# First expert pass: input transposes and their copies out of PSUM issued one tile earlier than the down projections

A Trainium2 kernel in raw Bass, reviewed for correctness before it was run.

## The reference

~~~python
import numpy as np
import jax
import jax.numpy as jnp
def _softmax(x, axis=-1):
    return jax.nn.softmax(x, axis=axis)
def _gelu(x):
    return jax.nn.gelu(x, approximate=True)
def _silu(x):
    return jax.nn.silu(x)
def _sigmoid(x):
    return jax.nn.sigmoid(x)
def _layernorm(x, axis=-1, eps=1e-05):
    m = jnp.mean(x, axis=axis, keepdims=True)
    v = jnp.var(x, axis=axis, keepdims=True)
    return (x - m) / jnp.sqrt(v + eps)
def _scatter_add(tgt, idx, src, axis=0):
    return tgt.at[idx].add(src)
def _segment_sum(src, seg, n):
    return jax.ops.segment_sum(src, seg, n)
kernel_name = 'mk_macaron_d1_jaxref_r8_b66e17'
def setup_inputs(seed: int=0):
    np.random.seed(seed)
    _w = jnp.asarray
    def _L0_attn_setup():
        import jax, jax.numpy as jnp
        import numpy as np
        D_MODEL, N_HEADS, D_FF = (128, 16, 512)
        SCALE = 0.1
        NUM_BITS = 8
        LEVELS = 1 << NUM_BITS
        HALF = LEVELS // 2
        MAX_EXP = 4
        EPS = 1e-05
        def pow2_weight(key, shape, max_exp=MAX_EXP):
            k1, k2 = jax.random.split(key)
            sign = jax.random.randint(k1, shape, -1, 2).astype(jnp.float32)
            e = jax.random.randint(k2, shape, max_exp, max_exp + 4).astype(jnp.float32)
            return sign * jnp.exp2(-e)
        def _layernorm(x, g, b):
            mu = jnp.mean(x, axis=-1, keepdims=True)
            var = jnp.var(x, axis=-1, keepdims=True)
            return (x - mu) * jax.lax.rsqrt(var + EPS) * g + b
        def _lookup_act(x):
            grid = (jnp.arange(LEVELS, dtype=jnp.float32) - HALF) * SCALE
            table = jax.nn.gelu(grid)
            idx = jnp.clip(jnp.round(x / SCALE).astype(jnp.int32) + HALF, 0, LEVELS - 1)
            return table[idx]
        def _linear_attention(x, wq, wk, wv, wo):
            B, S, D = x.shape
            H, Dh = (N_HEADS, D // N_HEADS)
            q = (x @ wq).reshape(B, S, H, Dh)
            k = (x @ wk).reshape(B, S, H, Dh)
            v = (x @ wv).reshape(B, S, H, Dh)
            phi_q = jax.nn.elu(q) + 1.0
            phi_k = jax.nn.elu(k) + 1.0
            kv = jnp.einsum('bshd,bshe->bhde', phi_k, v)
            z = jnp.sum(phi_k, axis=1)
            num = jnp.einsum('bshd,bhde->bshe', phi_q, kv)
            den = jnp.einsum('bshd,bhd->bsh', phi_q, z)[..., None] + 1e-06
            out = (num / den).reshape(B, S, D)
            return out @ wo
        key = jax.random.key(seed)
        ks = jax.random.split(key, 8)
        x = jax.random.normal(ks[0], (4, 256, D_MODEL), dtype=jnp.float32)
        return {'x': x, 'ln1_g': jnp.ones((D_MODEL,), jnp.float32), 'ln1_b': jnp.zeros((D_MODEL,), jnp.float32), 'wq': pow2_weight(ks[1], (D_MODEL, D_MODEL)), 'wk': pow2_weight(ks[2], (D_MODEL, D_MODEL)), 'wv': pow2_weight(ks[3], (D_MODEL, D_MODEL)), 'wo': pow2_weight(ks[4], (D_MODEL, D_MODEL)), 'ln2_g': jnp.ones((D_MODEL,), jnp.float32), 'ln2_b': jnp.zeros((D_MODEL,), jnp.float32), 'w1': pow2_weight(ks[5], (D_MODEL, D_FF)), 'w2': pow2_weight(ks[6], (D_FF, D_MODEL))}
    _L0_attn_in = _L0_attn_setup()
    def _L0_ffn_setup():
        import jax, jax.numpy as jnp
        import numpy as np
        D_MODEL = 128
        D_FF = 512
        N_EXPERTS = 8
        INIT_SCALE = 0.1
        def _trunc_normal(key, shape, std):
            return std * jax.random.truncated_normal(key, -2.0, 2.0, shape, dtype=jnp.float32)
        key = jax.random.key(seed)
        ks = jax.random.split(key, 5)
        x = jax.random.normal(ks[0], (4, 128, D_MODEL), dtype=jnp.float32)
        router_W = _trunc_normal(ks[1], (D_MODEL, N_EXPERTS), INIT_SCALE / np.sqrt(D_MODEL))
        router_b = jnp.zeros((N_EXPERTS,), dtype=jnp.float32)
        W1 = _trunc_normal(ks[2], (N_EXPERTS, D_MODEL, D_FF), INIT_SCALE / np.sqrt(D_MODEL))
        b1 = jnp.zeros((N_EXPERTS, D_FF), dtype=jnp.float32)
        W2 = _trunc_normal(ks[3], (N_EXPERTS, D_FF, D_MODEL), INIT_SCALE / np.sqrt(D_FF))
        b2 = jnp.zeros((N_EXPERTS, D_MODEL), dtype=jnp.float32)
        return {'x': x, 'router_W': router_W, 'router_b': router_b, 'W1': W1, 'b1': b1, 'W2': W2, 'b2': b2}
    _L0_ffn_in = _L0_ffn_setup()
    _d = {'L0_attn_x': _L0_attn_in['x'], 'L0_attn_ln1_g': _L0_attn_in['ln1_g'], 'L0_attn_ln1_b': _L0_attn_in['ln1_b'], 'L0_attn_wq': _L0_attn_in['wq'], 'L0_attn_wk': _L0_attn_in['wk'], 'L0_attn_wv': _L0_attn_in['wv'], 'L0_attn_wo': _L0_attn_in['wo'], 'L0_attn_ln2_g': _L0_attn_in['ln2_g'], 'L0_attn_ln2_b': _L0_attn_in['ln2_b'], 'L0_attn_w1': _L0_attn_in['w1'], 'L0_attn_w2': _L0_attn_in['w2'], 'L0_ffn_router_W': _L0_ffn_in['router_W'], 'L0_ffn_router_b': _L0_ffn_in['router_b'], 'L0_ffn_W1': _L0_ffn_in['W1'], 'L0_ffn_b1': _L0_ffn_in['b1'], 'L0_ffn_W2': _L0_ffn_in['W2'], 'L0_ffn_b2': _L0_ffn_in['b2']}
    _x0 = _d['L0_attn_x']
    _d['L0_attn_x'] = jax.random.normal(jax.random.fold_in(jax.random.key(seed), 1), (4, 512, 128), dtype=_x0.dtype)
    del _x0
    return _d
def reference(L0_attn_x, L0_attn_ln1_g, L0_attn_ln1_b, L0_attn_wq, L0_attn_wk, L0_attn_wv, L0_attn_wo, L0_attn_ln2_g, L0_attn_ln2_b, L0_attn_w1, L0_attn_w2, L0_ffn_router_W, L0_ffn_router_b, L0_ffn_W1, L0_ffn_b1, L0_ffn_W2, L0_ffn_b2):
    def _L0_attn_ref(x, ln1_g, ln1_b, wq, wk, wv, wo, ln2_g, ln2_b, w1, w2):
        import jax, jax.numpy as jnp
        import numpy as np
        D_MODEL, N_HEADS, D_FF = (128, 16, 512)
        SCALE = 0.1
        NUM_BITS = 8
        LEVELS = 1 << NUM_BITS
        HALF = LEVELS // 2
        MAX_EXP = 4
        EPS = 1e-05
        def pow2_weight(key, shape, max_exp=MAX_EXP):
            k1, k2 = jax.random.split(key)
            sign = jax.random.randint(k1, shape, -1, 2).astype(jnp.float32)
            e = jax.random.randint(k2, shape, max_exp, max_exp + 4).astype(jnp.float32)
            return sign * jnp.exp2(-e)
        def _layernorm(x, g, b):
            mu = jnp.mean(x, axis=-1, keepdims=True)
            var = jnp.var(x, axis=-1, keepdims=True)
            return (x - mu) * jax.lax.rsqrt(var + EPS) * g + b
        def _lookup_act(x):
            grid = (jnp.arange(LEVELS, dtype=jnp.float32) - HALF) * SCALE
            table = jax.nn.gelu(grid)
            idx = jnp.clip(jnp.round(x / SCALE).astype(jnp.int32) + HALF, 0, LEVELS - 1)
            return table[idx]
        def _linear_attention(x, wq, wk, wv, wo):
            B, S, D = x.shape
            H, Dh = (N_HEADS, D // N_HEADS)
            q = (x @ wq).reshape(B, S, H, Dh)
            k = (x @ wk).reshape(B, S, H, Dh)
            v = (x @ wv).reshape(B, S, H, Dh)
            phi_q = jax.nn.elu(q) + 1.0
            phi_k = jax.nn.elu(k) + 1.0
            kv = jnp.einsum('bshd,bshe->bhde', phi_k, v)
            z = jnp.sum(phi_k, axis=1)
            num = jnp.einsum('bshd,bhde->bshe', phi_q, kv)
            den = jnp.einsum('bshd,bhd->bsh', phi_q, z)[..., None] + 1e-06
            out = (num / den).reshape(B, S, D)
            return out @ wo
        x = x + _linear_attention(_layernorm(x, ln1_g, ln1_b), wq, wk, wv, wo)
        h = _layernorm(x, ln2_g, ln2_b)
        x = x + _lookup_act(h @ w1) @ w2
        return x
    def _L0_ffn_ref(x, router_W, router_b, W1, b1, W2, b2):
        import jax, jax.numpy as jnp
        import numpy as np
        D_MODEL = 128
        D_FF = 512
        N_EXPERTS = 8
        INIT_SCALE = 0.1
        def _trunc_normal(key, shape, std):
            return std * jax.random.truncated_normal(key, -2.0, 2.0, shape, dtype=jnp.float32)
        logits = jnp.einsum('bsd,de->bse', x.astype(jnp.float32), router_W) + router_b
        probs = jax.nn.softmax(logits, axis=-1)
        top1 = jnp.argmax(probs, axis=-1)
        mask = jax.nn.one_hot(top1, N_EXPERTS, dtype=x.dtype)
        gates = mask * probs.astype(x.dtype)
        h = jax.nn.relu(jnp.einsum('bsd,edf->besf', x, W1) + b1[:, None, :])
        y = jnp.einsum('besf,efd->besd', h, W2) + b2[:, None, :]
        out = jnp.einsum('bse,besd->bsd', gates, y)
        return out
    x = L0_attn_x
    x = x + 0.5 * _L0_ffn_ref(_layernorm(x, axis=-1), L0_ffn_router_W, L0_ffn_router_b, L0_ffn_W1, L0_ffn_b1, L0_ffn_W2, L0_ffn_b2)
    x = x + _L0_attn_ref(_layernorm(x, axis=-1), L0_attn_ln1_g, L0_attn_ln1_b, L0_attn_wq, L0_attn_wk, L0_attn_wv, L0_attn_wo, L0_attn_ln2_g, L0_attn_ln2_b, L0_attn_w1, L0_attn_w2)
    x = x + 0.5 * _L0_ffn_ref(_layernorm(x, axis=-1), L0_ffn_router_W, L0_ffn_router_b, L0_ffn_W1, L0_ffn_b1, L0_ffn_W2, L0_ffn_b2)
    return x
_drawn_inputs = setup_inputs
def setup_inputs(seed=0):
    import zlib
    import numpy as np
    out = dict(_drawn_inputs(seed))
    spreads = {'L0_attn_ln1_g': (1.0, 0.6),
     'L0_attn_ln1_b': (0.0, 0.8),
     'L0_attn_ln2_g': (1.0, 0.6),
     'L0_attn_ln2_b': (0.0, 2.0),
     'L0_ffn_router_b': (0.0, 0.719),
     'L0_ffn_b1': (0.0, 0.8),
     'L0_ffn_b2': (0.0, 0.708)}
    factors = {'L0_attn_wq': 8.0,
     'L0_attn_wk': 8.0,
     'L0_attn_wv': 8.0,
     'L0_attn_wo': 8.0,
     'L0_ffn_router_W': 6.52,
     'L0_ffn_W1': 8.0,
     'L0_ffn_W2': 8.0}
    for name, (base, spread) in spreads.items():
        noise = np.random.default_rng([zlib.crc32(name.encode()), seed]).standard_normal(out[name].shape)
        drawn = base * np.exp(spread * noise) if base else spread * noise
        out[name] = jnp.asarray(drawn.astype(out[name].dtype))
    for name, factor in factors.items():
        out[name] = (out[name] * factor).astype(out[name].dtype)
    return out
~~~

## The kernel before

This version passed the check below.

Parts that the change does not touch are left out, as marked.

~~~python
import numpy as np
import concourse.bass as bass
from concourse import mybir
from contextlib import ExitStack
P = 128
D = 128
B = 4
S = 512
TOK = B * S
T = TOK // P
GT = S // P
NG = T // GT
NE = 8
F = 512
FC = F // P
H = 16
DH = D // H
LEVELS = 256
HALF = LEVELS // 2
NT = (TOK + NE * (P - 1)) // P
NV = NG * NE
TPE = TOK // P
TPE_BITS = TPE.bit_length() - 1
UPTO = [(S * (g + 1) + NE * (P - 1)) // P for g in range(NG)]
BACK = {17: (0, 1), 18: (2, 3), 20: (4, 5), 21: (6, 7)}
PICKED = 2 * GT
PARTS = 2
NV1 = PARTS * NE
SURE = (TOK - S - NE * (P - 1) + P - 1) // P
CODES = NE * TPE + 1
ALIGNED = 32
MEAN_AT, RSTD_AT, TOK_AT, LG_AT = D, D + 1, D + 2, D + 4
PW = LG_AT + NE
FILL = CODES * P * PW // P
UNROLL = 8
RING = 4
FIRST = 3
LEAD = 4
AHEAD = UNROLL + 2
UNPACED, STEP, PACED_BACK = 5, 1.53, 2
DEEP = 4
FILL_AT, FILL_PARTS = 10, 4
ROWS_BY_ACT = 4
ROWS_BY_POOL = 3
POOL_ROWS = 2
W2_BY_ACT = 3
H1_BY_POOL = 2
WARM_START, WARM_FRONT, WARM_ROUTE, WARM_GATHER, WARM_STEP, WARM_TAIL = 14, 6, 16, 14, 6, 10
EPS = 1e-5
MAGIC = 1.5 * 2.0 ** 23
W1_AT, B1_AT, B2_AT, W2_AT, EW = 0, F, F + FC, F + FC + D, F + FC + D + FC * D
CW = W2_AT
def bc(ap, shape):
    return ap.broadcast_to(list(shape))
def macaron_kernel(nc, x_d, g1_d, b1_d, wq_d, wk_d, wv_d, wo_d, g2_d, b2_d, w1_d, w2_d,
# ... lines 56 to 58 left out
    ALU, ACT, AX = mybir.AluOpType, mybir.ActivationFunctionType, mybir.AxisListType.X
    x_v = x_d.rearrange("b (p j) d -> p b j d", j=GT)
    xn_scr = nc.dram_tensor("xn_scratch", [TOK, D], f32, kind="Internal").ap()
    xn_scr_v = xn_scr.rearrange("(b p j) d -> p b j d", b=NG, j=GT)
    slot_scr = nc.dram_tensor("slot_scratch", [NT * P, D], f32, kind="Internal").ap()
    slot_scr_v = slot_scr.rearrange("(k p) d -> p k d", p=P)
    row_scr = nc.dram_tensor("row_scratch", [CODES * P, PW], f32, kind="Internal").ap()
# ... lines 66 to 69 left out
    with ctx:
        def sb(name, shape, dt=f32):
            return ctx.enter_context(nc.sbuf_tensor(name, shape, dt))
        def sem(name):
            return ctx.enter_context(nc.semaphore(name))
# ... lines 75 to 177 left out
        bank = [ctx.enter_context(nc.psum_tensor(f"bank{i}", [P, 512], f32)) for i in range(8)]
# ... lines 179 to 288 left out
        PICKS = [[(0, 2), (2, 2)], [(g, 1) for g in range(NG)]]
        def picks(m, g=NG - 1):
            return m * len(PICKS[0]) + 1 + [first + n > g for first, n in PICKS[m]].index(True)
        LN = [(kind, b) for kind in ("m0", "l", "m1") for b in range(B)]
        LN_AT = {k: i + 1 for i, k in enumerate(LN)}
# ... lines 294 to 299 left out
        def load_list(eng, table, most):
            return nc.values_load_multi_w_load_instructions(
                table, [eng.engine], min_val=0, max_val=most,
                skip_runtime_bounds_check_because="the engine that makes the table clamps all of it to this range")[1]
        def within(value, most):
            return nc.s_assert_within(value, min_val=0, max_val=most, skip_runtime_bounds_check_because=
                                      "codes are clamped to 0 to 128, and 128 is taken as 127")
        def expert_of(code):
            return within(within(code - (code >> (TPE_BITS + 3)), NE * TPE - 1) >> TPE_BITS, NE - 1)
# ... lines 309 to 312 left out
        def tiles_of(g):
            return UPTO[g] - (UPTO[g - 1] if g else 0)
        def load_w2(eng, experts):
            for e in experts:
                eng.dma_start(ew[:, e, W2_AT:EW].rearrange("p (c d) -> p c d", d=D),
                              ew2_d[e, :, :].rearrange("(c p) d -> p c d", p=P)).then_inc(w2_in, 16)
        def up_bank(k, c):
            return bank[6] if k + 1 == NT and c >= FC // 2 else bank[(2, 3, 7)[k % 3]]
        def ups_before_down(m, k):
            first = k + 2 if m == 0 and k > DEEP else k + 1
            return range(first, min(NT, k + (3 if m == 0 and k >= DEEP else 2)))
        def xn_bank(m, g):
            return 0 if m else g % 2
        def hidden_bank(c):
            return bank[(2, 3, 4, 1)[c]]
        def row_bank(b, j):
            return bank[(7, 6, 1, 3)[j]] if b + 1 == B else bank[6 + b % 2]
        def logits_bank(m, g):
            return 5 if m or g < 2 else 6
        block = ctx.enter_context(nc.Block(no_gpsimd_drain=True))
        @block.sync
# ... lines 334 to 396 left out
        def _(pool):
# ... lines 398 to 451 left out
            def normaliser(at):
                kind, n = LN[at]
                pool.wait_ge(stats_ready, at + 1)
                a, ts = at % 2, slice(n * GT, (n + 1) * GT)
                v = pay[:, ts, RSTD_AT:RSTD_AT + 1] if kind == "m1" else mv[:, ts, 1:2]
                g.tensor_scalar(vin[:, a, :, 0:1], v, 1.0, EPS, ALU.mult, ALU.add).then_inc(pool_chain, 1)
                chain[0] += 1
# ... lines 459 to 546 left out
            def second_rows(b):
                pool.wait_ge(rstd_ready, LN_AT["l", b])
                if b == 0:
                    pool.wait_ge(h1T_ps, 3)
                else:
                    pool.wait_ge(h2T_ps, b - 1)
                for t in range(b * GT, (b + 1) * GT):
# ... lines 554 to 556 left out
            def residuals(b):
                if b % 2 == 0:
                    pool.wait_ge(h2_by_pool, 1 + b // 2)
                else:
                    pool.wait_ge(h2_ready, 1 + b // 2)
                g.tensor_tensor(out=xi[:, b * GT:(b + 1) * GT, :], in0=xi[:, b * GT:(b + 1) * GT, :],
# ... lines 563 to 598 left out
            for b in range(1, B):
                ahead_of = GT // 2 if b + 1 < B else 1
                scatter_rows(b - 1, range(ahead_of))
                normaliser(LN_AT["m1", b] - 1)
# ... lines 603 to 606 left out
        def _(act):
            A = nc.scalar.activation
# ... lines 609 to 623 left out
            def experts(m):
                for k in range(NT):
# ... lines 626 to 628 left out
                    for c in range(FC):
                        if k + 1 == NT and c % 2 == 0:
                            act.wait_ge(last_ps, m * FC // 2 + 1 + c // 2)
                        last = A(hT[:, t.slot, c * P:(c + 1) * P], up_bank(k, c)[:, c * P:(c + 1) * P],
                                 ACT.Relu, scale=0.5 if m else 1.0, bias=ewc[t.ahead][:, B1_AT + c:B1_AT + c + 1])
                    last.then_inc(hT_ready, 1)
                    if m == 1:
# ... lines 636 to 660 left out
            def store_xn(g):
                if g == POOL_ROWS:
                    act.wait_ge(xn_by_pool, 1)
                else:
                    act.wait_ge(xn_ready, 1 + g - (g > POOL_ROWS))
                act.dma_start(xn_scr_v[:, g, :, :], xn[:, g * GT:(g + 1) * GT, :]).then_inc(xn_stored[g], 16)
# ... lines 667 to 782 left out
        def _(pe):
# ... lines 784 to 789 left out
            def turn_xn(m, g):
                if m == 0:
                    pe.wait_ge(x_in[g], 16)
                else:
                    pe.wait_ge(x3_ready, g + 1)
                    pe.wait_ge(h2T_ready, B)
                if g >= 2 - m:
                    pe.wait_ge(xnT_ready, m * NG + g - 1 + m)
                for j in range(GT):
                    t = g * GT + j
                    last = nc.tensor.transpose(bank[xn_bank(m, g)][:, j * P:(j + 1) * P],
                                               pay[:, t, 0:D] if m else x[:, t, :], ident[:, :])
                last.then_inc(xnT_ps, 1)
            def turn_last(j):
                pe.wait_ge(x3_ready, NG + j)
                if j == 0:
                    pe.wait_ge(xnT_ready, 2 * NG - 1)
                turned = nc.tensor.transpose(bank[0 if j < 2 else 4][:, j * P:(j + 1) * P],
                                             pay[:, T - GT + j, 0:D], ident[:, :])
                if j % 2 == 1:
# ... lines 810 to 818 left out
            def logits(m, g):
                pe.wait_ge(xnT_ready, m * NG + g + 1)
                pe.wait_ge(rwc_ready, 1)
                if m == 1 and g >= 1:
                    pe.wait_ge(pos_ready, g)
                at = 0 if m else g % 2 * GT
                for j in range(GT):
                    last = mm(bank[logits_bank(m, g)][:, (at + j) * NE:(at + j + 1) * NE], xnT[:, g * GT + j, :], rwc[:, :], start=True, stop=True)
                last.then_inc(logits_ps, 1)
            def ranks():
                R = bank[3]
# ... lines 830 to 857 left out
            def tile_list():
                pe.wait_ge(tcol_ready, 1)
                mm(bank[5][0:NV, 2:3], sel_end[:, :, :].rearrange("v g e -> v (g e)"), tcol[:, :],
                   start=False, stop=True, skip_group_check=True)
                mm(bank[5][0:NV, 3:4], sel_step[:, :, :].rearrange("v g e -> v (g e)"), tcol[:, :],
                   start=False, stop=True, skip_group_check=True).then_inc(steps_ps, 1)
                keep_warm(1)
                pe.wait_ge(inv_ready, 1)
                mm(bank[6][:, 0:NT], ones_v[0:NV - 1, :], inv[0:NV - 1, :], start=False, stop=True,
                   skip_group_check=True).then_inc(code_ps, 1)
            def ranks1(b):
                ts = slice(b * GT, (b + 1) * GT)
                R = bank[5][:, GT * NE:2 * GT * NE]
                if b == NG - 1:
                    mm(bank[4][0:NV1, 0:1], whole1[:, :], ones_v[0:1, 0:1], start=True, stop=False, skip_group_check=True)
                    mm(bank[4][0:NV1, 2:4], ident[0:NV1, 0:NV1], add_step[0:NV1, :], start=False, stop=False,
                       skip_group_check=True)
                    mm(bank[6][:, 0:NT], ones_v[0:1, :], tileid[0:1, :], start=True, stop=False, skip_group_check=True)
                pe.wait_ge(oh_ready, picks(1, b))
                if b == 0:
                    pe.wait_ge(pay_ready, 2)
                if b == NG - 1:
                    mm(bank[6][:, NT:NT + 1], oh[:, :, :].rearrange("p t e -> p (t e)"), ones_bf[:, 0:1],
                       start=False, stop=True, skip_group_check=True).then_inc(hits_ps, 1)
                mm(R, ones_bf[0:1, :], ecapb[0:1, :, :], start=True, stop=False, skip_group_check=True)
                mm(R, before[:, :], oh[:, ts, :], start=False, stop=False, skip_group_check=True)
                if b >= 1:
                    pe.wait_ge(ohsum_ready, b)
                    mm(R, ones_bf[:, :], bc(ohsum[:, :].unsqueeze(1), [P, GT, NE]), start=False, stop=False,
                       skip_group_check=True)
                for j in range(GT - 1):
                    last = mm(R[:, (j + 1) * NE:GT * NE], ones_bf[:, :],
                              bc(oh[:, b * GT + j, :].unsqueeze(1), [P, GT - 1 - j, NE]),
                              start=False, stop=j == GT - 2, skip_group_check=True)
                last.then_inc(rank1_ps, 1)
            def tile_list1():
                first = NG - PARTS
                pe.wait_ge(hits_ready, 2)
                mm(bank[4][0:NV1, 0:1], sums[:, 0:PARTS, :].rearrange("p g e -> p (g e)"), hits[:, :],
                   start=False, stop=True, skip_group_check=True).then_inc(counts_ps, 1)
                keep_warm(2)
                pe.wait_ge(tcol_ready, 2)
                mm(bank[4][0:NV1, 2:3], sel_end[0:NV1, first:NG, :].rearrange("v g e -> v (g e)"), tcol1[:, :],
                   start=False, stop=True, skip_group_check=True)
                mm(bank[4][0:NV1, 3:4], sel_step[0:NV1, first:NG, :].rearrange("v g e -> v (g e)"), tcol1[:, :],
                   start=False, stop=True, skip_group_check=True).then_inc(steps_ps, 1)
                keep_warm(2)
                pe.wait_ge(inv_ready, 2)
                mm(bank[6][:, 0:NT], ones_v[0:NV1 - 1, :], inv1[0:NV1 - 1, :], start=False, stop=True,
                   skip_group_check=True).then_inc(code_ps, 1)
            def sources():
                pe.wait_ge(inq_ready, 1)
                for t in range(T):
                    if t < T - ROWS_BY_ACT - ROWS_BY_POOL:
                        pe.wait_ge(inr_ready, t + 1)
                    elif t < T - ROWS_BY_ACT:
                        pe.wait_ge(inr_by_pool, t + 1 - (T - ROWS_BY_ACT - ROWS_BY_POOL))
                    else:
                        pe.wait_ge(inr_by_act, t + 1 - (T - ROWS_BY_ACT))
                    last = mm(bank[4][:, 0:NT], inr[:, t, :], inq[:, t, :], start=t == 0, stop=t == T - 1)
                last.then_inc(src_ps, 1)
            def turn_first():
                pe.wait_ge(h1_ready, 1)
                for j in range(GT):
                    last = nc.tensor.transpose(bank[0][:, j * P:(j + 1) * P], h1[:, 0, j, :], ident[:, :])
                last.then_inc(h1T_ps, 1)
            def experts(m, e):
                def turn(k):
                    t = Tile(k)
                    if m == 0:
                        pe.wait_ge(g_in[t.ahead], 16 * (1 + t.round))
                    else:
                        pe.wait_ge(xg_ready, t.k + 1)
                    nc.tensor.transpose(bank[t.parity][:, 0:P], Xg[:, t.ahead, :], ident[:, :]).then_inc(xg_T, 1)
                def up(k):
                    t = Tile(k)
                    pe.wait_ge(ewc_in[t.ahead], 16 * (m * uses(t.ahead) + 1 + t.round))
                    pe.wait_ge(xT_ready, m * NT + 1 + t.k)
                    for c in range(FC):
                        last = mm(up_bank(k, c)[:, c * P:(c + 1) * P], ewc[t.ahead][:, c * P:(c + 1) * P],
                                  xT[:, t.slot, :], start=True, stop=True)
                        if k + 1 == NT and c % 2 == 1:
                            last.then_inc(last_ps, 1)
                    if k + 1 < NT:
                        last.then_inc(h_ps, 1)
                def down(k):
                    t = Tile(k)
                    pe.wait_ge(hT_ready, m * NT + 1 + t.k)
                    if m == 0 and k == 0:
                        pe.wait_ge(w2_in, 16 * NE)
                    if k + 2 - m >= NT:
                        pe.wait_ge(o_ready if m else y_ready, t.k - 1)
                    for c in range(FC):
                        last = mm(bank[4 + t.parity][:, 0:D], hT[:, t.slot, c * P:(c + 1) * P],
                                  ew[:, bass.ds(e[k], 1), W2_AT + c * D:W2_AT + (c + 1) * D].squeeze(1), start=c == 0, stop=c == FC - 1)
                    last.then_inc(y_ps, 1)
                turn(0)
                keep_warm(2 if m else 1)
                up(0)
                turn(1)
                for k in range(NT):
                    for n in ups_before_down(m, k):
                        if n + 1 < NT:
                            turn(n + 1)
                        up(n)
                    if m == 0 and k + 1 == NT:
                        turn_first()
                    down(k)
            turn_xn(0, 0)
            pe.wait_ge(rw_in, 16)
            mm(bank[4][:, 0:NE], avg[:, :], rw[:, :], start=True, stop=True).then_inc(rwmean_ps, 1)
            turn_xn(0, 1)
            for g in range(NG):
                if g + 2 < NG:
                    turn_xn(0, g + 2)
                if g < 2:
                    keep_warm(1)
                logits(0, g)
                if g == 1:
                    pe.wait_ge(eb_in, 16)
                    nc.tensor.transpose(bank[7][:, 0:NE * FC], eb1r[:, :], ident[0:NE * FC, 0:NE * FC]).then_inc(eb1_T, 1)
            ranks()
            tile_list()
            keep_warm(5)
            pe.wait_ge(eid_ready, 1)
            e = load_list(pe, eid[0:1, 0:NT], NE - 1)
            sources()
            keep_warm(11)
            experts(0, e)
            pe.wait_ge(w_in, 16 * 10)
            keep_warm(2)
            def turn1(b):
                if b == 1:
                    pe.wait_ge(h1_by_dve, 1)
                else:
                    pe.wait_ge(h1_by_pool, b - 1)
                    pe.wait_ge(h1_ready, b)
                for j in range(GT):
                    last = nc.tensor.transpose(bank[0][:, j * P:(j + 1) * P], h1[:, b % 2, j, :], ident[:, :])
                last.then_inc(h1T_ps, 1)
            def keys_values(b):
                pe.wait_ge(h1T_ready, b + 1)
                if b >= 1:
                    pe.wait_ge(v_out, b)
                for bk, at, done in ((3, 0, k_ps), (4, D, v_ps)):
                    if b == 0 and bk == 4:
                        pe.wait_ge(y_ready, NT)
                    for j in range(GT):
                        last = mm(bank[bk][:, j * D:(j + 1) * D], h1T[:, b % 2, j * P:(j + 1) * P],
                                  wkv[:, at:at + D], start=True, stop=True)
                    last.then_inc(done, 1)
            def queries(b):
                if b >= 1:
                    pe.wait_ge(q_out, b)
                mm(bank[2][:, :], wq[:, :], h1T[:, b % 2, :], start=True, stop=True).then_inc(q_ps, 1)
            def sum_kv(b):
                s = b % 2
                pe.wait_ge(phik_ready, b + 1)
                pe.wait_ge(v_out, b + 1)
                for j in range(GT):
                    last = mm(bank[5][:, 0:D + 1], phik[:, s, j, :], vx[:, s, j, :], start=j == 0, stop=j == GT - 1)
                last.then_inc(kvsum_ps, 1)
            def numerators(b):
                s = b % 2
                pe.wait_ge(KVm_ready, b + 1)
                pe.wait_ge(phiq_ready, b + 1)
                if b >= 1:
                    pe.wait_ge(x2_ready, b)
                for j in range(GT):
                    last = mm(bank[6 + j // 2][:, (j % 2) * (D + H):(j % 2 + 1) * (D + H)],
                              phiq[:, s, j * P:(j + 1) * P], KVm[:, s, :], start=True, stop=True)
                last.then_inc(num_ps, 1)
            def turn_att(b):
                pe.wait_ge(att_ready, b + 1)
                for j in range(GT):
                    last = nc.tensor.transpose(bank[1][:, j * P:(j + 1) * P], att[:, b % 2, j, :], ident[:, :])
                last.then_inc(attT_ps, 1)
            def project(b):
                pe.wait_ge(attT_ready, b + 1)
                for j in range(GT):
                    last = mm(bank[6][:, j * P:(j + 1) * P], attT[:, b % 2, j * P:(j + 1) * P], wo[:, :],
                              start=True, stop=True)
                last.then_inc(wo_ps, 1)
            def turn2(b):
                if b % 2 == 0:
                    pe.wait_ge(h2_by_pool, 1 + b // 2)
                else:
                    pe.wait_ge(h2_ready, 1 + b // 2)
                if b >= 1:
                    pe.wait_ge(h2T_ready, b)
                for j in range(GT):
                    last = nc.tensor.transpose(bank[0][:, j * P:(j + 1) * P], h1[:, b % 2, j, :], ident[:, :])
                last.then_inc(h2T_ps, 1)
            def up2(b, chunks=range(FC)):
                pe.wait_ge(h2T_ready, b + 1)
# ... lines 1053 to 1058 left out
            def down2(b):
                if b >= 2:
                    pe.wait_ge(x3_ready, 3 if b + 1 == B else b - 1)
                pe.wait_ge(act_ready, (b + 1) * FC)
                for j in range(GT):
                    if j == 1 and b >= 1:
                        logits(1, b - 1)
                    if j == GT - 1 and b >= 1:
                        ranks1(b - 1)
                        if b + 1 == B:
# ... lines 1069 to 1075 left out
            for b in range(B):
                keys_values(b)
                queries(b)
                if b == 0:
                    turn1(1)
                    sum_kv(b)
                else:
                    turn_att(b - 1)
                    sum_kv(b)
                    project(b - 1)
                    if b + 1 < B:
                        turn1(b + 1)
                    else:
                        turn2(0)
                numerators(b)
# ... lines 1091 to 1119 left out
        def _(dve):
# ... lines 1121 to 1138 left out
            def pick(m, g, n=1):
                ts, nt = slice(g * GT, (g + n) * GT), n * GT
                lg_at = pay[:, ts, LG_AT:PW] if m else lg[:, ts, :]
                scale = pay[:, ts, RSTD_AT:RSTD_AT + 1] if m else rstd[:, ts, 0:1]
                dve.wait_ge(logits_ps, m * NG + g + n)
                dve.wait_ge(rstd_ready, LN_AT[f"m{m}", g + n - 1])
# ... lines 1145 to 1152 left out
                dve.wait_ge(lg_ready, picks(m, g))
                if m == 0 and g == 0:
                    dve.wait_ge(const_ready, 3)
                link(v.scalar_tensor_tensor(out=key[:, ts, :], in0=lg_at, scalar=0.0,
# ... lines 1157 to 1178 left out
            def route():
# ... lines 1180 to 1186 left out
                R = bank[3]
# ... lines 1188 to 1192 left out
                                ).then_inc(inv_ready, 1)
                dve.wait_ge(dve_chain, pos_done)
                link(v.tensor_scalar(qf[:, :], pos[:, :], 1.0 / P, -0.498046875, ALU.mult, ALU.add))
                qf_done = later(v.tensor_scalar(qf[:, :], qf[:, :], MAGIC, MAGIC, ALU.add, ALU.subtract))
                dve.wait_ge(dve_chain, qf_done)
                v.scalar_tensor_tensor(out=rf[:, :], in0=qf[:, :], scalar=-float(P), in1=pos[:, :],
                                       op0=ALU.mult, op1=ALU.add).then_inc(rf_ready, 1)
                dve.wait_ge(rf_ready, 1)
                row_hits(range(2))
                dve.wait_ge(code_ps, 1)
                v.tensor_scalar(codei[:, :], bank[6][:, 0:NT], NE * TPE - 1.0, None, ALU.min).then_inc(whole_ready, 1)
                dve.wait_ge(whole_ready, 1)
                v.tensor_scalar(eid[:, :], codei[:, :], TPE_BITS, None, ALU.arith_shift_right).then_inc(eid_ready, 1)
                v.tensor_tensor(out=inq[:, :, :], in0=bc(bank[6][:, 0:NT].unsqueeze(1), [P, T, NT]),
                                in1=bc(qf[:, :].unsqueeze(2), [P, T, NT]), op=ALU.is_equal).then_inc(inq_ready, 1)
                row_hits(range(2, T - ROWS_BY_ACT - ROWS_BY_POOL))
                list_sources()
                link(v.tensor_tensor(out=kq[:, :, :], in0=inq[:, :, :], in1=bc(tileid[:, :].unsqueeze(1), [P, T, NT]),
                                     op=ALU.mult))
                link(v.tensor_reduce(ktok[:, :], kq[:, :, :], AX, ALU.add))
                v.scalar_tensor_tensor(out=posu[:, :], in0=ktok[:, :], scalar=float(P), in1=rf[:, :],
                                       op0=ALU.mult, op1=ALU.add).then_inc(posu_ready, 1)
                gates()
            def place(b):
                ts = slice(b * GT, (b + 1) * GT)
                R = bank[5][:, GT * NE:2 * GT * NE].rearrange("p (t e) -> p t e", e=NE)
                dve.wait_ge(rank1_ps, b + 1)
                link(v.tensor_tensor(out=v3[:, ts, :], in0=R, in1=oh[:, ts, :], op=ALU.mult))
                with nc.allow_low_precision(reason="a sum of one whole number below 2 to the 14 and zeros"):
                    v.tensor_reduce(posu1[:, ts], v3[:, ts, :], AX, ALU.add).then_inc(pos_ready, 1)
                if b + 1 < NG:
                    with nc.allow_low_precision(reason="sums of up to 16 ones"):
                        v.tensor_reduce(ohsum[:, :], oh[:, 0:(b + 1) * GT, :].rearrange("p t e -> p e t"), AX, ALU.add
                                        ).then_inc(ohsum_ready, 1)
            def take_hits():
                dve.wait_ge(hits_ps, 2)
                v.tensor_copy(hits[:, :], bank[6][:, NT:NT + 1]).then_inc(hits_ready, 1)
            def list_tiles():
                dve.wait_ge(counts_ps, 2)
                v.tensor_scalar(tcol1[:, :], bank[4][0:NV1, 0:1], MAGIC, MAGIC, ALU.add, ALU.subtract).then_inc(tcol_ready, 1)
                dve.wait_ge(steps_ps, 2)
                v.tensor_scalar(inv1[:, :], tileid[0:NV1, :], bank[4][0:NV1, 2:3], bank[4][0:NV1, 3:4], ALU.is_ge, ALU.mult
                                ).then_inc(inv_ready, 1)
                dve.wait_ge(code_ps, 2)
                link(v.tensor_scalar(codei[:, :], bank[6][:, 0:NT], NE * TPE - 1.0, None, ALU.min))
                v.tensor_scalar(lists[:, 1, 0:NT], codei[:, :], TPE_BITS, None, ALU.arith_shift_right).then_inc(list_ready, 1)
                v.tensor_scalar(lists[:, 0, 0:NT], bank[6][:, 0:NT], CODES - 1.0, None, ALU.min).then_inc(codes_ready, 1)
            def experts(m):
                def take_x(k):
                    t = Tile(k)
                    dve.wait_ge(xg_T, m * NT + 1 + t.k)
                    v.tensor_copy(xT[:, t.slot, :], bank[t.parity][:, 0:P]).then_inc(xT_ready, 1)
                def take_y(k):
                    t = Tile(k)
                    dve.wait_ge(y_ps, m * NT + 1 + t.k)
                    if m == 0:
                        v.tensor_tensor(out=ysb[:, t.k, :], in0=bank[4 + t.parity][:, 0:D],
                                        in1=ewc[t.ahead][:, B2_AT:W2_AT], op=ALU.add).then_inc(y_ready, 1)
                    else:
                        dve.wait_ge(dve_chain, rest_done[k])
                        v.scalar_tensor_tensor(out=ysb[:, k, :], in0=bank[4 + t.parity][:, 0:D],
                                               scalar=gate1[:, k:k + 1], in1=ysb[:, k, :], op0=ALU.mult, op1=ALU.add
                                               ).then_inc(o_ready, 1)
                def normal(k):
                    t = Tile(k)
                    dve.wait_ge(xp_in[t.ahead], 16 * (1 + t.round))
                    if k >= UNROLL:
                        dve.wait_ge(xg_T, NT + 1 + k - UNROLL)
                    v.tensor_scalar(Xg[:, t.ahead, :], Xp[:, t.ahead, 0:D], Xp[:, t.ahead, MEAN_AT:MEAN_AT + 1],
                                    Xp[:, t.ahead, RSTD_AT:RSTD_AT + 1], ALU.subtract, ALU.mult).then_inc(xg_ready, 1)
                rest_done = {}
                def rest_of_rows(k):
                    t = Tile(k)
                    dve.wait_ge(ex1_ready, k + 1)
                    link(v.tensor_reduce(sum1[:, k:k + 1], ex1[:, t.ahead, :], AX, ALU.add))
                    link(v.reciprocal(gate1[:, k:k + 1], sum1[:, k:k + 1]))
                    rest_done[k] = later(v.scalar_tensor_tensor(
                        out=ysb[:, k, :], in0=ewc[t.ahead][:, B2_AT:W2_AT], scalar=gate1[:, k:k + 1],
                        in1=Xp[:, t.ahead, 0:D], op0=ALU.mult, op1=ALU.add))
                if m == 1:
                    normal(0)
                take_x(0)
                if m == 1:
                    normal(1)
                take_x(1)
                if m == 1:
                    normal(2)
                for k in range(NT):
                    if m == 1 and k + 3 < NT:
                        normal(k + 3)
                    for n in ups_before_down(m, k):
                        if n + 1 < NT:
                            take_x(n + 1)
                    if m == 1:
                        rest_of_rows(k)
                    take_y(k)
                    if m == 0 and k == 19:
                        finish_rstd(0)
                    if m == 0 and k in BACK:
                        take_back(BACK[k])
            def take_back(tiles):
                g = tiles[0] // GT
                if tiles[0] % GT == 0:
                    dve.wait_ge(yb_in[g], 16 * GT)
                for t in tiles:
                    x_done = v.scalar_tensor_tensor(out=x[:, t, :], in0=Yg[:, t, :], scalar=gate[:, t:t + 1],
                                                    in1=x[:, t, :], op0=ALU.mult, op1=ALU.add)
                link(x_done)
                for t in tiles:
                    stat_done = v.bn_stats(stat[:, t % GT, :], x[:, t, :])
                if (tiles[-1] + 1) % GT == 0:
                    link(stat_done)
                    first_variances(g)
            def first_variances(b):
                ts = slice(b * GT, (b + 1) * GT)
                for j in range(GT):
                    last = v.bn_aggr(mv[:, b * GT + j, :], stat[:, j, :])
                link(last)
                v.tensor_scalar(avar[:, ts, 0:1], mv[:, ts, 1:2], 1.0, EPS, ALU.mult, ALU.add).then_inc(a_var, 1)
                v.tensor_scalar(avar[:, ts, 1:2], mv[:, ts, 1:2], 1.0 + EPS, EPS * EPS, ALU.mult, ALU.add).then_inc(a_var, 1)
            def first_statistics(b):
                for j in range(GT):
                    last = v.bn_stats(stat[:, j, :], x[:, b * GT + j, :])
                link(last)
                first_variances(b)
            def finish_rstd(b):
                ts = slice(b * GT, (b + 1) * GT)
                dve.wait_ge(a_guess, b + 1)
                link(v.scalar_tensor_tensor(out=astep[:, :, :], in0=aguess[:, ts, :], scalar=-0.5, in1=aguess[:, ts, :],
                                            op0=ALU.mult, op1=ALU.mult))
                link(v.tensor_tensor(out=astep[:, :, :], in0=astep[:, :, :], in1=avar[:, ts, :], op=ALU.mult))
                link(v.scalar_tensor_tensor(out=rstd[:, ts, :], in0=astep[:, :, :], scalar=1.5, in1=aguess[:, ts, :],
                                            op0=ALU.add, op1=ALU.mult))
                v.scalar_tensor_tensor(out=shift[:, ts, :], in0=rstd[:, ts, :], scalar=-1.0,
                                       in1=bc(mv[:, ts, 0:1], [P, GT, 2]), op0=ALU.mult, op1=ALU.mult).then_inc(a_ready, 1)
            def combine(g):
                dve.wait_ge(yb_in[g], 16 * GT)
                for t in range(g * GT, (g + 1) * GT):
                    last = v.scalar_tensor_tensor(out=x[:, t, :], in0=Yg[:, t, :], scalar=gate[:, t:t + 1],
                                                  in1=x[:, t, :], op0=ALU.mult, op1=ALU.add)
                link(last)
            def begin0(g):
                dve.wait_ge(x_in[g], 16)
                statistics("m0", g, x)
            dve.wait_ge(const_ready, 2)
            for i in range(NG):
                last = v.tensor_reduce(sums[:, i, :], ident[:, 0:(NG - i) * GT * NE].rearrange("p (t e) -> p e t", e=NE),
                                       AX, ALU.add)
            link(last)
            v.tensor_scalar(sums[:, :, :], sums[:, :, :], 1.0 / P, None, ALU.mult).then_inc(sums_ready, 1)
            begin0(0)
            begin0(1)
            dve.wait_ge(rwmean_ps, 1)
            v.tensor_tensor(out=rwc[:, :], in0=rw[:, :], in1=bank[4][:, 0:NE], op=ALU.subtract).then_inc(rwc_ready, 1)
            first_shift(0)
            begin0(2)
            first_shift(1)
            begin0(3)
            dve.wait_ge(rb_in, 16)
            pick(0, 0, 2)
            first_shift(2)
            dve.wait_ge(eb1_T, 1)
            v.tensor_copy(ew[:, :, B1_AT:B2_AT], bank[7][:, 0:NE * FC].rearrange("p (e c) -> p e c", c=FC)
                          ).then_inc(ebias_ready, 1)
            pick(0, 2, 2)
            first_shift(3)
            route()
            experts(0)
            def phi(dst, e, r, done):
                v.scalar_tensor_tensor(out=dst, in0=e, scalar=1.0, in1=r, op0=ALU.min, op1=ALU.add).then_inc(done, 1)
            def second_batch_rows():
                dve.wait_ge(a_ready, 2)
                for t in range(GT, 2 * GT):
                    last = v.tensor_scalar(h1[:, 1, t - GT, :], x[:, t, :], rstd[:, t, 1:2], shift[:, t, 1:2],
                                           ALU.mult, ALU.add)
                last.then_inc(h1_by_dve, 1)
            def phi_k(b):
                s = b % 2
                dve.wait_ge(k_out, b + 1)
                phi(phik[:, s, :, :], ek[:, s, :, :], rk[:, s, :, :], phik_ready)
            def phi_q(b):
                s = b % 2
                dve.wait_ge(q_out, b + 1)
# ... lines 1376 to 1486 left out
_INS = ['L0_attn_x', 'L0_attn_ln1_g', 'L0_attn_ln1_b', 'L0_attn_wq', 'L0_attn_wk', 'L0_attn_wv', 'L0_attn_wo',
        'L0_attn_ln2_g', 'L0_attn_ln2_b', 'L0_attn_w1', 'L0_attn_w2', 'L0_ffn_router_W', 'L0_ffn_router_b',
        'L0_ffn_W1', 'L0_ffn_b1', 'L0_ffn_W2', 'L0_ffn_b2']
_OUTS = [((B, S, D), 'float32')]
def kernel(**inputs):
# ... lines 1492 to 1497 left out
    for name in _INS:
        a = _np.ascontiguousarray(inputs[name])
        arrays[f"in_{name}_dram"] = a
        args.append(nc.dram_tensor(f"in_{name}_dram", a.shape, _mybir.dt.from_np(a.dtype), kind="ExternalInput").ap())
    for i, (shape, dtype) in enumerate(_OUTS):
        dt = _mybir.dt.from_np(_np.dtype(dtype))
        args.append(nc.dram_tensor(f"out_{i}_dram", shape, dt, kind="ExternalOutput").ap())
# ... lines 1505 to 1509 left out
~~~

## The change

In the first feed-forward pass, from tile DEEP on, the tensor engine now issues the transpose of a tile further ahead before the current down projection instead of after it. The vector engine copies that transposed tile out of PSUM before it takes the current result. The next up projection should then find its input ready and the tensor engine should not idle behind the copy. The explicit wait of the last down projections on the vector engine is widened by one tile to fit, and the second pass keeps its order.

~~~diff
--- before.py
+++ after.py
@@ -944,9 +944,9 @@
                     t = Tile(k)
                     pe.wait_ge(hT_ready, m * NT + 1 + t.k)
                     if m == 0 and k == 0:
                         pe.wait_ge(w2_in, 16 * NE)
-                    if k + 2 - m >= NT:
+                    if k + 3 - 2 * m >= NT:
                         pe.wait_ge(o_ready if m else y_ready, t.k - 1)
                     for c in range(FC):
                         last = mm(bank[4 + t.parity][:, 0:D], hT[:, t.slot, c * P:(c + 1) * P],
                                   ew[:, bass.ds(e[k], 1), W2_AT + c * D:W2_AT + (c + 1) * D].squeeze(1), start=c == 0, stop=c == FC - 1)
@@ -955,12 +955,19 @@
                 keep_warm(2 if m else 1)
                 up(0)
                 turn(1)
                 for k in range(NT):
+                    if m == 0 and k == DEEP:
+                        turn(k + 2)
                     for n in ups_before_down(m, k):
-                        if n + 1 < NT:
-                            turn(n + 1)
-                        up(n)
+                        if m == 0 and k >= DEEP:
+                            up(n)
+                            if n + 2 < NT:
+                                turn(n + 2)
+                        else:
+                            if n + 1 < NT:
+                                turn(n + 1)
+                            up(n)
                     if m == 0 and k + 1 == NT:
                         turn_first()
                     down(k)
             turn_xn(0, 0)
@@ -1279,11 +1286,14 @@
                     normal(2)
                 for k in range(NT):
                     if m == 1 and k + 3 < NT:
                         normal(k + 3)
+                    if m == 0 and k == DEEP:
+                        take_x(k + 2)
                     for n in ups_before_down(m, k):
-                        if n + 1 < NT:
-                            take_x(n + 1)
+                        to = n + (2 if m == 0 and k >= DEEP else 1)
+                        if to < NT:
+                            take_x(to)
                     if m == 1:
                         rest_of_rows(k)
                     take_y(k)
                     if m == 0 and k == 19:
~~~

## The check

The check is the build for the chip, then a run in the instruction-level simulator with its race detector on. The run must end, and the outputs must be finite and agree with the reference within bounds. The ways it can end:

A. it passes
B. a data race: two accesses to the same memory (SBUF, PSUM or DRAM) that nothing orders, a PSUM bank conflict among them
C. a semaphore race: a wait that different increments can meet, or an increment or clear that is not ordered with a wait and can change what the wait sees
D. deadlock or hang: instructions wait on each other for ever, whether the build finds the cycle, the simulator stops, or the run times out
E. NaN or inf turns up in an output or on the way
F. wrong values: finite, but they differ from the reference by more than the check allows
G. a read of memory that was never written or still holds another tile's data, or an access out of bounds
H. the build refuses the kernel: no space, an operand or instruction that the hardware rules do not allow, or a check of the builder such as low-precision accumulation
I. the chip stops the program with an error

## The review, before the run

The constants give NT = 3064 // 128 = 23 and DEEP = 4. For m = 0, `ups_before_down` yields k+1 for k < 4, then 5 and 6 for k = 4, then k+2 up to k = 20.

**Order after the change, m = 0**
- PE, k < 4: turn(k+2), up(k+1), down(k).
- PE, k = 4: turn(6), up(5), turn(7), up(6), turn(8), down(4).
- PE, k ≥ 5: up(k+2), turn(k+4), down(k).
- DVE, k < 4: take_x(k+2), take_y(k).
- DVE, k = 4: take_x(6), take_x(7), take_x(8), take_y(4).
- DVE, k ≥ 5: take_x(k+4), take_y(k).

Each of tiles 0 to 22 is turned once and taken once, in order, so the `xg_T` and `xT_ready` totals are unchanged.

**Found safe**
- Banks 0 and 1 (turn): turn(k+4) follows up(k+2), which waits `xT_ready` for take_x(k+2), the previous reader of that parity. turn(6) follows up(4).
- `xT` slots: take_x(j) waits for turn(j), which still follows up(j-2).
- Up banks 2, 3 and 7, and `hT`: the order of up against down is untouched.
- `turn_first` in bank 0: up(22) has waited for take_x(22).
- Deadlock: take_x(k+4) needs turn(k+4), which stands before down(k). down(k) needs at most take_y(k-2), and at k = 4, behind up(6), take_y(3), which needs only down(3). No cycle appears.
- m = 1: `k + 3 - 2 * m >= NT` is still k ≥ 22, and both orders are as before.
- Dtypes, shapes and operands are unchanged.

**Least trusted: banks 4 and 5 under `down`**

down(k) writes `bank[4 + t.parity][:, 0:D]`. The previous reader of that bank is take_y(k-2). Only k ≥ 20 now waits on `y_ready` explicitly; smaller k rely on the `xT_ready` wait inside the preceding up.

Before the change, down(k) followed up(k+2), which waited for take_x(k+2). DVE issued that copy in trip k-1, after take_y(k-2). Being in order, the copy's increment proved the bank free, and k ≥ 21, which has no such up, waited explicitly.

Now take_x(k+2) is issued in trip k-2, ahead of take_y(k-2). Its increment proves only that take_y(k-3) is done, which concerns the other bank. With numbers:
- down(4): up(6) waits take_x(6), after take_y(3). It needs take_y(2). Safe.
- down(5): up(7) waits take_x(7), after take_y(3). It needs take_y(3). Safe.
- down(6): up(8) waits `xT_ready` ≥ 9, which is take_x(8). DVE runs take_x(8) before take_y(4). down(6) overwrites bank 4, which take_y(4) reads. Not ordered.
- down(7): up(9) waits take_x(9), before take_y(5). Bank 5 is not ordered.
- The same holds up to down(19), where up(21) waits take_x(21), issued before take_y(17).
- down(20) to down(22): `y_ready` ≥ k-1 covers take_y(k-2). Safe.

The other visible waits do not close the gap. `hT_ready` for tile k comes from ScalarE after up(k), which proves only an older copy. The turn(k+4) before down(k) waits on `g_in` alone. Reloads of `ewc` and `Xg` buffers should concern tiles about 8 to 10 back, though that code is not shown. take_x(k+3), which does follow take_y(k-2), is first waited for by up(k+3), after down(k).

The explicit wait therefore has to start at k = 6 for m = 0, not 20.

The overlap is a TensorE write and a VectorE read of the same columns and partitions of one bank. The Trainium skill's PSUM page says the hardware does not arbitrate this and that semaphores must guard it. In time, take_y(k-2) would usually finish while PE does two ups and another down, so values would probably be right. A detector that looks for ordering should still report it.

**Chances**
A 13%, B 80%, C 1%, D 2%, E 0.5%, F 2%, G 1%, H 0.3%, I 0.2%.

Forecast: B

## The result

The version failed with a data race.

~~~text
PsumBankConflict: PSUM bank conflict (core 0): PE WRITE(bank4) and the earlier DVE READ(bank4) both use PSUM bank 4, partitions 0-31, and nothing orders them: the earlier instruction is DVE instruction #98 and engine PE is only synchronized with DVE instructions through #97. Two engines may not access one 2048-byte PSUM bank within the same 32-partition quadrant at the same time, reads included and whether or not their bytes overlap (here partitions 0-127 on DVE and 0-127 on PE): the bank is one single-ported RAM per partition and the hardware does not arbitrate. On trn2 the NEFF runs to completion and NRT reports TRAINIUM_NC_ERROR_TYPE_PSUM_COLLISION (NRT_EXEC_COMPLETED_WITH_ERR, code 1004), a colliding read can return corrupted data and a colliding Activation or DVE write is mostly dropped; measured for every pairing of a PE write, an Activation read or write and a DVE read or write in one block, clean across quadrants and across banks. Order the two with a semaphore wait, or put them on different banks. (neuron-cc's scheduler fences such pairs, in a pass concourse does not run; Tile serializes the accesses to each PSUM bank.)
Prior Instruction I-4653 : DVE TensorTensor wait:S[y_ps]>=5 out=[dt.float32@ysb_set+512:[[2944, 128], [1, 128]]] in=[dt.float32@bank4_set:[[512, 128], [1, 128]], dt.float32@ewc_own_set+3092:[[5152, 128], [1, 128]]] op=AluOpType.add  update:S[y_ready]++1
Current Instruction I-2482 :  PE Matmult out=[dt.float32@bank4_set:[[512, 128], [1, 128]]] in=[dt.float32@ew_set:R[PE_tmp_2480][[9248, 128], [1, 128]], dt.float32@hT_set+1024:[[2048, 128], [1, 128]]] start_tensor_calc=True stop_tensor_calc=False tile_size=(128, 128) tile_position=(0, 0) 
~~~

## The repair

A later version passed the same check. Against the failing version:

~~~diff
--- before.py
+++ after.py
@@ -939,19 +939,19 @@
                         if k + 1 == NT and c % 2 == 1:
                             last.then_inc(last_ps, 1)
                     if k + 1 < NT:
                         last.then_inc(h_ps, 1)
                 def down(k):
                     t = Tile(k)
                     pe.wait_ge(hT_ready, m * NT + 1 + t.k)
                     if m == 0 and k == 0:
                         pe.wait_ge(w2_in, 16 * NE)
-                    if k + 3 - 2 * m >= NT:
+                    if k >= (NT - 1 if m else DEEP):
                         pe.wait_ge(o_ready if m else y_ready, t.k - 1)
                     for c in range(FC):
                         last = mm(bank[4 + t.parity][:, 0:D], hT[:, t.slot, c * P:(c + 1) * P],
                                   ew[:, bass.ds(e[k], 1), W2_AT + c * D:W2_AT + (c + 1) * D].squeeze(1), start=c == 0, stop=c == FC - 1)
                     last.then_inc(y_ps, 1)
                 turn(0)
                 keep_warm(2 if m else 1)
                 up(0)
                 turn(1)
~~~

## Why

**What is overwritten.** `down(k)` writes `bank[4 + t.parity][:, 0:D]`. The last reader of that bank is `take_y(k-2)`, which reads `bank[4 + t.parity][:, 0:D]` and writes `ysb`. The write must wait until that read has completed.

**How it was ordered before the change.** In the first pass no wait on `y_ready` stood in `down(k)` for k below 21. The order came indirectly:
- `up(k+2)` stands just before `down(k)` on PE from k = 4 to 20 and waits `xT_ready` for `take_x(k+2)`.
- DVE issued `take_x(k+2)` in trip k-1 (in trip 4 for k = 4), after the `take_y(k-2)` of trip k-2.
- DVE runs in order, so that increment also proved the read done.

**What the change did.** On DVE, `to = n + (2 if m == 0 and k >= DEEP else 1)` and the extra `take_x(k + 2)` at k = DEEP move each copy from tile 8 on one trip earlier. For k from 6 to 20, `take_x(k+2)` is now issued in trip k-2, before `take_y(k-2)`. Its increment therefore proves only `take_y(k-3)`, which reads the other bank. The new condition `k + 3 - 2 * m >= NT` (NT = 23) puts the explicit wait at k = 20, 21 and 22 only. Tiles 6 to 19 have neither protection.

**The reported pair.**
- The DVE instruction waits `S[y_ps]>=5`. In the first pass `take_y` waits for `m * NT + 1 + t.k`, so this is tile 4. Its output at `ysb_set+512` agrees, since 4 × 128 = 512.
- PE's matmul is the first of a group (`start_tensor_calc=True`) and reads `hT_set+1024`. With 512 columns to a slot that is slot 2 of 4, which fits tile 6. The definition of `Tile` is left out, so this step is an inference.
- In trip 4 DVE issues `take_x(6)`, `take_x(7)`, `take_x(8)`, `take_y(4)`. PE reaches `down(6)` after `up(8)`, which waits for `take_x(8)`. That copy stands directly before `take_y(4)`, which fits "only synchronized with DVE instructions through #97" with the read being #98.
- `down(4)` and `down(5)` are safe: `take_x(6)` and `take_x(7)` come after `take_y(3)`.

**The repair.** The only line shown as changed is `if k >= (NT - 1 if m else DEEP):`. For m = 0 every `down(k)` from tile 4 on now waits `y_ready` for k-1. Each first-pass `take_y` adds one to `y_ready`, so k-1 means tiles 0 to k-2 have been taken. `down(6)` waits for 5, which is `take_y(4)`.

This is a cure: it adds the missing order and leaves the earlier issue of transposes and copies in place. At tiles 4 and 5 the wait repeats an order that already holds. For m = 1 the condition is k ≥ 22, as in both earlier versions, so that half has nothing to do with the fault.

The early `turn` calls on PE do not race by themselves. They allow the early copies, and it is the place of those copies on DVE that took the order away.

**Not settled.** A wait starting at k = 6 should suffice by the same count; not run. No timing is shown for the repaired version, and no run shows wrong values from the race.

## On a chip

It could do harm: the Trainium skill's PSUM page says a TensorE write and a VectorE read in one bank and quadrant at once are not arbitrated, end with status 1004 and can return wrong data to the reader. By the code, `take_y(4)` can start once `down(4)` is done, and PE still has `up(7)`, `down(5)` and `up(8)` to run before `down(6)`, so an actual overlap looks unlikely. No chip run is shown.

## The review in hindsight

The review was right in the letter and in the pair of accesses. The deciding step was to ask what each `xT_ready` increment proves about DVE's position: "Its increment proves only that take_y(k-3) is done, which concerns the other bank."

It then counted trip by trip, found tiles 4 and 5 still safe and put the first open case at `down(6)` against `take_y(4)` in bank 4. That agrees with `S[y_ps]>=5` and with the slot offset in the tool text. It also checked the other waits on PE's path, such as `hT_ready` and `g_in`, before calling the gap open.

Its remedy, a wait from k = 6, is two tiles tighter than the repair that passed and was not run. One slip has no effect on the result: before the change the copy for k = 4, `take_x(6)`, was issued in trip 4, not in trip k-1, and still after `take_y(2)`.

## What to carry to other kernels

When a change moves a producer's instruction earlier in an in-order engine's stream, list every buffer reuse that relied on that instruction's increment to prove the ones before it. Here a copy moved ahead of a read, and the copy's semaphore stopped covering the read although no wait on it changed. When an explicit wait stands only on the last trips of a loop, find what orders the other trips and recount it after the reorder. On PSUM, check that each reuse of a bank is ordered after every other engine's earlier access to it; a wait on the reader's own semaphore, at the count of that read, makes the order with that read visible in the code.
